# A change to a kernel

A Trainium2 kernel in raw Bass. Each change is traced through the code before it is run; then its result is given, and at the end why.

## The inputs

The reference program's inputs, by name, type and shape:

~~~text
x: float32 [4, 128, 128]
ctx_1024: float32 [4, 2048, 128]
mask_BxSxS2_bk1: bool [4, 128, 2048]
L0_xattn_Wq: float32 [128, 128]
L0_xattn_bq: float32 [128]
L0_xattn_Wk: float32 [128, 128]
L0_xattn_bk: float32 [128]
L0_xattn_Wv: float32 [128, 128]
L0_xattn_bv: float32 [128]
L0_xattn_Wo: float32 [128, 128]
L0_xattn_bo: float32 [128]
L0_attn_rms_w: float32 [128]
L0_attn_in_proj_w: float32 [128, 800]
L0_attn_in_proj_b: float32 [800]
L0_attn_conv_w: float32 [256, 4]
L0_attn_conv_b: float32 [256]
L0_attn_gate_w: float32 [256, 112]
L0_attn_gate_b: float32 [112]
L0_attn_log_dt_scale: float32 [16]
L0_attn_Q_w: float32 [256, 256]
L0_attn_readout_w: float32 [32, 256]
L0_attn_out_w: float32 [256, 128]
L0_attn_gn_w: float32 [256]
L0_attn_gn_b: float32 [256]
L0_attn_D_param: float32 [256]
L0_ffn_kernel: float32 [128, 128]
L0_ffn_bias: float32 [128]
L0_ffn_a: float32 [128, 16]
L0_ffn_b: float32 [16, 128]
~~~

## The kernel

This version passes the check below. Parts that the changes do not touch are left out, as marked.

~~~python
from contextlib import ExitStack
import concourse.bass as bass
from concourse import mybir
ALU = mybir.AluOpType
ACT = mybir.ActivationFunctionType
F32 = mybir.dt.float32
BF16 = mybir.dt.bfloat16
U8 = mybir.dt.uint8
U16 = mybir.dt.uint16
I32 = mybir.dt.int32
AX = mybir.AxisListType
P = 128
NB = 4
S = 128
DM = 128
NK = 2048
H = 16
DH = DM // H
BLK = 512
KT = BLK // P
TOK = NB * S
DI = 256
HD = DI // H
C = 4
NC = S // C
NPAIR = C * (C - 1) // 2
BIG = 1.0e30
SCALE = float(DH) ** -0.5
EPS_LN = 1e-5
EPS_RMS = 1e-6
GN = 16
LN2 = 0.6931471805599453
ONES_PAIR = 1.0 + 0x3F80 / 2.0 ** 23
NBLK = NK // BLK
UNITS = 2 * KT
ALL_MASKED = NB * (NK - BLK) // 2 * 0x0101
K_LEVEL = [0, 1, 2, 0, 1, 0]
Q_LEVEL = [0, 0, 0, 1, 1, 2]
NTERM = len(K_LEVEL)
MROW = NTERM * DH
VEC = {n: i for i, n in enumerate(
# ... lines 42 to 45 left out
NVEC = len(VEC)
def perceiver_kernel(nc, x, ctx_t, mask, wq, wk, wv, wo, vec, rows, ident, avg, heads, w_in, w_gate, w_q, w_read,
                     w_out, ffn_w, ffn_at, ffn_b, out):
    ctx = ExitStack()
    with ctx:
        def sb(name, shape, dt=F32):
            return ctx.enter_context(nc.sbuf_tensor(name, shape, dt))
        def pb(name, shape, dt=F32):
            return ctx.enter_context(nc.psum_tensor(name, shape, dt))
        def sem(name):
            return ctx.enter_context(nc.semaphore(name))
        scratch = nc.dram_tensor("scratch", [2 * DI + 2 * H + 9 * H, TOK], F32, kind="Internal").ap()
        ROW_K, ROW_Q, ROW_V, ROW_G = 0, DI, 2 * DI, 2 * DI + 2 * H
        ROW_N = ROW_G + 7 * H
        x_sb = sb("x_sb", [P, NB, DM])
        ctx_sb = sb("ctx_sb", [P, NB, BLK])
        mask_sb = sb("mask_sb", [P, NB, NK], U8)
# ... lines 63 to 99 left out
        q_stack = sb("q_stack", [P, H, TOK], BF16)
# ... lines 101 to 116 left out
        def chain_view(stack, half):
            flat = stack[:, :, :].rearrange("p h k -> p (h k)").bitcast(F32)
            return flat[:, 2048 * half:2048 * (half + 1)]
# ... lines 120 to 127 left out
        SLOT = C + 1
        NS = (NC + 1) * SLOT
# ... lines 130 to 132 left out
        def carve(n):
            at[0] += n
            return flat2[:, at[0] - n:at[0]]
# ... lines 136 to 179 left out
        T = dict(zip(names, room))
        ab, ee, uu, lnu, corr, sp = (pair(v_flat, 3 + i) for i in range(6))
# ... lines 182 to 207 left out
        some_open = sb("some_open", [P, 1])
        go_general = sb("go_general", [1, 1], I32)
# ... lines 210 to 217 left out
        SA = [pb(f"SA{i}", [P, BLK]) for i in range(2)]
        SB = [pb(f"SB{i}", [P, 2, BLK]) for i in range(2)]
        MI = pb("MI", [P, BLK])
        OT = pb("OT", [P, BLK])
        s_x, s_vec, s_id, s_wq, s_wk, s_wv, s_wo, s_rows = (sem(n) for n in (
            "s_x", "s_vec", "s_id", "s_wq", "s_wk", "s_wv", "s_wo", "s_rows"))
        s_ctx = [sem(f"s_ctx{i}") for i in range(2)]
        s_mask = sem("s_mask")
        s_mask_rest = sem("s_mask_rest")
# ... lines 227 to 231 left out
        ot_zeroed = sem("ot_zeroed")
# ... lines 233 to 245 left out
        k_done = sem("k_done")
        k_copied = sem("k_copied")
        k_split_done = sem("k_split_done")
        k_stacked = [sem(f"k_stacked{b}") for b in range(NB)]
        v_done = sem("v_done")
        v_copied = sem("v_copied")
        score_done = sem("score_done")
        max_done = sem("max_done")
        mneg_done = sem("mneg_done")
        mT_done = sem("mT_done")
        mT_copied = sem("mT_copied")
        m_stacked = sem("m_stacked")
        unit_scored = sem("unit_scored")
        unit_exp = sem("unit_exp")
        unit_pv = sem("unit_pv")
        o_copied = sem("o_copied")
        oT_done = sem("oT_done")
        attn_done = sem("attn_done")
        aT_done = sem("aT_done")
        aT_copied = sem("aT_copied")
        wo_done = sem("wo_done")
        x1_done = sem("x1_done")
        stored = sem("stored")
        act_done = sem("act_done")
        xb_done = sem("xb_done")
# ... lines 271 to 327 left out
        count_done = sem("count_done")
        flag_done = sem("flag_done")
# ... lines 330 to 353 left out
        rq_done = sem("rq_done")
        turn_done = sem("turn_done")
        chunks_done = sem("chunks_done")
        pool_retrieved = sem("pool_retrieved")
        norms_summed = sem("norms_summed")
        g_masked = sem("g_masked")
        g_fade_arg = sem("g_fade_arg")
        g_fade = sem("g_fade")
        g_merged = sem("g_merged")
        g_step = sem("g_step")
        dve_post = sem("dve_post")
        PRE = H // 2
        AHEAD_UNITS = 6
        def heads_of_unit(n):
            first = H + 2 * n + min(n, AHEAD_UNITS)
            return [h for h in range(first, first + (3 if n < AHEAD_UNITS else 2)) if h < NB * H]
        def col(name, n=P):
            return vec_sb[0:n, VEC[name]:VEC[name] + 1]
        kc = chunked(k_ch, C)
        qc = chunked(q_ch, C)
        g1 = pair_tmp[:, 0:HD * NC * 3].rearrange("p (d c j) -> p d c j", d=HD, j=3)
        inner_c = chunked(inner, C)
        tot = [tot_buf[:, NC * 2 * i:NC * 2 * (i + 1)].rearrange("p (a c) -> p a c", a=2) for i in range(2)]
        FIRST_CHUNKS = 8
        DVE_CHUNKS = 4
        POOL_CHUNKS = [(0, 8), (8, 8), (16, 8), (24, NC - DVE_CHUNKS - 24)]
        def retrieve(eng, run, settle, c0, n):
            cs = slice(c0, c0 + n)
# ... lines 382 to 397 left out
        def _(sp):
            sp.dma_start(x_sb[:, :, :], x.rearrange("b s d -> s b d")).then_inc(s_x, 16)
            sp.dma_start(wk_sb[:, :], wk).then_inc(s_wk, 16)
            sp.dma_start(ctx_sb[:, 0, :], ctx_t[0, :, NK - BLK:NK]).then_inc(s_ctx[0], 16)
            sp.dma_start(wq_sb[:, :], wq).then_inc(s_wq, 16)
            sp.dma_start(ctx_sb[:, 1:NB, :], ctx_t[1:NB, :, NK - BLK:NK].rearrange("b d k -> d b k")).then_inc(s_ctx[1], 16)
            sp.dma_start(wv_sb[:, :], wv).then_inc(s_wv, 16)
            sp.dma_start(rows_sb[:, :, :], rows).then_inc(s_rows, 16)
            sp.dma_start(wo_sb[:, :], wo).then_inc(s_wo, 16)
            for b in range(NB):
                sp.wait_ge(k_split_done, b + 1)
                sp.wait_ge(kst_filled if b else kst0_filled, b or 3)
                for t in range(NTERM):
                    sp.dma_start(k_stack[b][DH * t:DH * (t + 1), :, :], k_split[:, b, K_LEVEL[t], :])\
                      .then_inc(k_stacked[b], 16)
                if b == 0:
                    sp.wait_ge(q_split_done, 1)
                    sp.wait_ge(qst_filled, 1)
                    for t in range(NTERM // 2):
                        sp.dma_start(q_stack[DH * t:DH * (t + 1), :, :], q_split[:, Q_LEVEL[t], :]).then_inc(q_stacked_lo, 16)
                    sp.dma_start(mask_sb[:, :, 0:NK - BLK], mask.rearrange("b q k -> q b k")[:, :, 0:NK - BLK])\
                        .then_inc(s_mask_rest, 16)
            sp.wait_ge(flag_done, 1)
            with sp.If(sp.value_load(go_general[0:1, 0:1]) != 0):
                for b in range(NB):
                    sp.wait_ge(k_stacked[b], 16 * NTERM)
                sp.wait_ge(mask_ready, NB)
                with sp.Fori(0, NB) as b:
                    with sp.Fori(0, NBLK) as k:
                        n = b * NBLK + k
                        sp.wait_ge(g_merged, n + 1)
                        sp.dma_start(ctx_sb[:, 0, :], ctx_t[bass.ds(b, 1), :, bass.ds(k * BLK, BLK)]
                                     .rearrange("o d k -> d (o k)")).then_inc(g_ctx, 16)
                        sp.dma_start(mask_sb[:, 0, 0:BLK], mask[bass.ds(b, 1), :, bass.ds(k * BLK, BLK)]
# ... lines 432 to 436 left out
                        sp.wait_ge(mT_copied, n + 2)
                        sp.dma_start(q_cur[MROW:MROW + 3, :, :], m_t[:, 0, :]).then_inc(m_stacked, 16)
            with sp.Else():
                sp.nop()
            sp.nop()
            sp.wait_ge(x1_done, 1)
            for dst, src in ((w_in_sb[:, :], w_in), (w_gate_sb[:, :, :], w_gate), (w_q_sb[:, :, :], w_q),
                             (w_rd[:, :, :], w_read[0]), (w_rs[:, :, :], w_read[1]), (w_out_sb[:, :, :], w_out),
                             (fw_sb[:, :], ffn_w), (fat_sb[:, :], ffn_at), (fb_sb[:, :], ffn_b), (avg_sb[:, :], avg), (heads_sb[:, :, :], heads)):
                sp.dma_start(dst, src).then_inc(s_late, 16)
            sp.wait_ge(kp_copied, 2)
            sp.dma_start(scratch[ROW_K:ROW_K + DI, :].rearrange("(i p) t -> p i t", i=2), kq_rows[:, 0:2, :])\
# ... lines 449 to 492 left out
        def _(pool):
            pool.memset(q_stack[:, :, :].bitcast(F32), 0.0).then_inc(qst_filled, 1)
            pool.memset(v_ones[:, :, :, :, DH:DH + 1], 1.0).then_inc(v_ones_set, 1)
            pool.memset(k_stack[1][:, :, :].bitcast(F32), ONES_PAIR).then_inc(kst_filled, 1)
# ... lines 497 to 515 left out
            G = nc.gpsimd
# ... lines 517 to 523 left out
            for i in range(2):
                pool.wait_ge(kp_copied, i + 1)
                G.tensor_tensor(squares[:, i, :], kq_rows[:, i, :], kq_rows[:, i, :], ALU.mult).then_inc(squared, 1)
            pool.tensor_scalar(w_rs[:, :, :], w_rs[:, :, :], col("sgn"), 1.0, ALU.mult, ALU.mult).then_inc(wrs_done, 1)
            pool.wait_ge(k_loaded, 32)
            G.tensor_tensor(g1[:, :, :, 0:2], kc[:, :, :, 2:4], kc[:, :, :, 1:2].to_broadcast([P, HD, NC, 2]), ALU.mult)\
# ... lines 530 to 536 left out
            def run(ins):
                pool_n[0] += 1
                ins.then_inc(pool_done, 1)
            def settle():
                pool.wait_ge(pool_done, pool_n[0])
            def twist(re, im, dst, src, by, p0, p1):
                run(G.tensor_tensor(p0, src, by[0], ALU.mult))
                run(G.tensor_tensor(p1, src, by[1], ALU.mult))
                settle()
                run(G.tensor_tensor(re(dst), re(p0), im(p1), ALU.subtract))
                run(G.tensor_tensor(im(dst), im(p0), re(p1), ALU.add))
# ... lines 548 to 551 left out
            for r, off in enumerate((1, 2)):
                X, Y = inside[r % 2], inside[1 - r % 2]
# ... lines 554 to 563 left out
            while off < NC:
                X, Y = tot[r % 2], tot[1 - r % 2]
# ... lines 566 to 585 left out
            def product(dst, x0, x1_):
                run(G.tensor_tensor(T[dst][:, :], T[x0][:, :], T[x1_][:, :], ALU.mult))
                settle()
# ... lines 589 to 614 left out
        def _(act):
# ... lines 616 to 619 left out
            act.wait_ge(ln_var, 1)
            nc.scalar.activation(lnv[:, :], mv[:, :, 1], ACT.Ln, bias=col("eps_ln")).then_inc(act_done, 1)
            act.wait_ge(act_done, 1)
            nc.scalar.activation(rstd[:, :], lnv[:, :], ACT.Exp, scale=-0.5).then_inc(ln_rstd, 1)
            def k_evac(b):
                act.wait_ge(k_done, b + 1)
                src = SB[b // 2][:, b % 2, :]
                nc.scalar.activation(k_f[:, b, :], src, ACT.Identity, bias=col("bk")).then_inc(k_copied, 1)
                nc.scalar.activation(k_split[:, b, 0, :], src, ACT.Identity, bias=col("bk")).then_inc(k_copied, 1)
            act.wait_ge(xnT_done, 1)
            nc.scalar.activation(xn_t[:, :], MI[:, :], ACT.Copy).then_inc(xnT_copied, 1)
            k_evac(0)
            act.wait_ge(q_done, 1)
            nc.scalar.activation(q_f[:, :], SA[0][:, :], ACT.Identity, bias=col("bq")).then_inc(q_copied, 1)
            nc.scalar.activation(q_split[:, 0, :], SA[0][:, :], ACT.Identity, bias=col("bq")).then_inc(q_copied, 1)
            k_evac(1)
            mask_q = mask.rearrange("b q k -> q b k")
            act.dma_start(mask_sb[:, :, NK - BLK:NK], mask_q[:, :, NK - BLK:NK]).then_inc(s_mask, 16)
            k_evac(2)
            k_evac(3)
            def v_evac(b):
                act.wait_ge(v_done, b + 1)
                nc.scalar.activation(v_ones[:, b, :, :, 0:DH],
                                     SB[b // 2][:, b % 2, :].rearrange("p (t h d) -> p t h d", t=KT, h=H), ACT.Copy)\
                    .then_inc(v_copied, 1)
            act.wait_ge(v_ones_set, 1)
            for b in range(NB):
                v_evac(b)
            def m_evac(b, part=None):
                act.wait_ge(mT_done, b + 2 if b else part + 1)
                rows_ = 3 * H if b else 24
                nc.scalar.activation(m_t[0:rows_, b if part != 1 else NB, :], MI[0:rows_, 0:S // 2].bitcast(BF16), ACT.Copy)\
                    .then_inc(mT_copied, 1)
            def m_stack(b, part, src):
                act.dma_start(q_stack[MROW:MROW + 3, 8 * part:8 * part + 8, S * b:S * (b + 1)], src).then_inc(m_stacked, 16)
            act.wait_ge(s_mask_rest, 16)
            nc.scalar.activation(probs_flat.bitcast(BF16)[:, 0:NB * (NK - BLK) // 2].rearrange("p (b k) -> p b k", b=NB),
                                 mask_sb[:, :, 0:NK - BLK].bitcast(U16), ACT.Copy, accum_out=mask_sum[:, :])\
                .then_inc(sum_done, 1)
            def general_block(n):
                act.wait_ge(g_kproj, n + 1)
                for dst in (k_f[:, 0, :], k_split[:, 0, 0, :]):
                    nc.scalar.activation(dst, SB[0][:, 0, :], ACT.Identity, bias=col("bk")).then_inc(g_kcopied, 1)
                act.wait_ge(g_fade_arg, n + 1)
                nc.scalar.activation(fade[:, :], fade_arg[:, :], ACT.Exp, scale=SCALE).then_inc(g_fade, 1)
                act.wait_ge(mT_done, n + 2)
                nc.scalar.activation(m_t[:, 0, :], MI[0:3 * H, 0:S], ACT.Copy).then_inc(mT_copied, 1)
                for u in range(UNITS):
                    act.wait_ge(unit_scored, n * UNITS + u + 1)
                    if u >= 2:
                        act.wait_ge(unit_pv, n * UNITS + u - 1)
                    nc.scalar.activation(probs[:, u % 2, :, :],
                                         SB[u % 2][:, :, :].rearrange("p a (c s) -> p (a c) s", c=4),
                                         ACT.Exp, scale=SCALE).then_inc(unit_exp, 1)
                act.wait_ge(unit_pv, n * UNITS + UNITS)
                nc.scalar.activation(o_sb[:, 0, :], OT[:, :], ACT.Copy).then_inc(o_copied, 1)
            m_evac(0, 0)
            act.wait_ge(flag_done, 1)
            with act.If(act.value_load(go_general[0:1, 0:1]) != 0):
                with act.Fori(0, NB) as b:
# ... lines 680 to 683 left out
            with act.Else():
                act.wait_ge(mT_copied, 1)
                m_stack(0, 0, m_t[0:24, 0, :])
                for n in range(8 * NB):
# ... lines 688 to 691 left out
                    nc.scalar.activation(probs[:, n % 3, :, :], SB[n % 2][:, :, :].rearrange("p a (c s) -> p (a c) s", c=4),
                                         ACT.Exp, scale=SCALE).then_inc(unit_exp, 1)
                    if u == 0 and b >= 1:
                        act.wait_ge(unit_pv, n)
                        nc.scalar.activation(o_sb[:, (b - 1) % 2, :], OT[:, :], ACT.Copy).then_inc(o_copied, 1)
                    if u == 2 and b >= 1:
                        act.wait_ge(aT_done, b)
                        nc.scalar.activation(attn_t[:, (b - 1) % 2, :], MI[:, 0:S], ACT.Copy).then_inc(aT_copied, 1)
                    if n == 1:
                        m_evac(0, 1)
                        act.wait_ge(mT_copied, 2)
                        m_stack(0, 1, m_t[0:24, NB, :])
                    if u == (5 if b else 6) and b + 1 < NB:
                        m_evac(b + 1)
                        act.wait_ge(mT_copied, b + 3)
                        for part in range(2):
                            m_stack(b + 1, part, m_t[24 * part:24 * part + 24, b + 1, :])
                act.wait_ge(unit_pv, 8 * NB)
                nc.scalar.activation(o_sb[:, (NB - 1) % 2, :], OT[:, :], ACT.Copy).then_inc(o_copied, 1)
                act.wait_ge(aT_done, NB)
                nc.scalar.activation(attn_t[:, (NB - 1) % 2, :], MI[:, 0:S], ACT.Copy).then_inc(aT_copied, 1)
            act.nop()
            def root_recip(dst, tmp, src, eps, ready, value, done, scale=1.0):
                act.wait_ge(ready, value)
                n = act_n[0] = act_n[0] + 1
                nc.scalar.activation(tmp, src, ACT.Ln, bias=eps, scale=scale).then_inc(act_done, 1)
                act.wait_ge(act_done, n)
                nc.scalar.activation(dst, tmp, ACT.Exp, scale=-0.5).then_inc(done, 1)
# ... lines 720 to 723 left out
            act.wait_ge(xnT_done, 2)
            nc.scalar.activation(xr_t[:, :], MI[:, :], ACT.Copy, scale=col("rms")).then_inc(xnT_copied, 1)
            act.wait_ge(pad_zeroed, 1)
            for i in range(2):
                act.wait_ge(xg_done, i + 1)
                nc.scalar.activation(xg[:, i, :, 3:], SB[0][:, i, :].rearrange("p (b t) -> p b t", b=NB), ACT.Identity,
                                     bias=col(f"xg_b{i}")).then_inc(xg_copied, 1)
            for i in range(2):
                act.wait_ge(kp_done, i + 1)
                nc.scalar.activation(kq_rows[:, i, :], SB[1][:, i, :], ACT.Identity, bias=col(f"k_b{i}")).then_inc(kp_copied, 1)
            act.wait_ge(vp_done, 1)
            nc.scalar.activation(v_rows, SA[0][0:2 * H, :], ACT.Identity, bias=col("v_b", 2 * H)).then_inc(vp_copied, 1)
            for i in range(2):
                act.wait_ge(conv_done, i + 1)
                nc.scalar.activation(sigc[:, i, :], conv[:, i, :], ACT.Sigmoid).then_inc(sigc_done, 1)
            for i in range(2):
                act.wait_ge(z_done, i + 1)
                nc.scalar.activation(sigz[:, i, :], (SA[1], OT)[i][:, :], ACT.Sigmoid, bias=col(f"z_b{i}"))\
                    .then_inc(sigz_done, 1)
            def root_of_norm(y, tmp, src):
                nc.scalar.activation(tmp, src, ACT.Ln, scale=2.0 ** 30, bias=col("norm_floor")).then_inc(act_done, 1)
                act_n[0] += 1
                act.wait_ge(act_done, act_n[0])
                return nc.scalar.activation(y, tmp, ACT.Exp, scale=-0.5, bias=col("root_back"))
            act.wait_ge(norms_summed, 1)
            nc.scalar.activation(knorm_rows, SB[1][0:H, 0, :], ACT.Copy).then_inc(norm_copied, 1)
            act.wait_ge(gate_done, 1)
            nc.scalar.activation(g_rows, MI[0:7 * H, :], ACT.Identity, bias=col("gate_b", 7 * H)).then_inc(gate_copied, 1)
            for i in range(2):
                act.wait_ge(qp_done, i + 1)
# ... lines 754 to 761 left out
            nc.scalar.activation(ee[:, :, :], ab[:, :, :], ACT.Exp, scale=-1.0).then_inc(exp_g, 1)
            nc.scalar.activation(elds[:, :], col("log_dt"), ACT.Exp).then_inc(exp_g, 1)
            act.wait_ge(knorm_loaded, 32)
            root_of_norm(T["nrm"][:, :], T["lnk"][:, :], T["nk"][:, :]).then_inc(kroot_done, 1)
# ... lines 766 to 804 left out
        def _(dve):
            count = [0]
            dve_done = dve_early
            def step(ins):
                count[0] += 1
                ins.then_inc(dve_done, 1)
            def link(ins):
                step(ins)
                dve.wait_ge(dve_done, count[0])
            def sharpen(y, x, tmp):
                dve.wait_ge(dve_done, count[0])
                link(nc.vector.tensor_tensor(tmp, x, y, ALU.mult))
                link(nc.vector.scalar_tensor_tensor(tmp, tmp, -0.5, y, ALU.mult, ALU.mult))
                link(nc.vector.scalar_tensor_tensor(y, tmp, 1.5, y, ALU.add, ALU.mult))
            nc.vector.memset(OT[:, :], 0.0).then_inc(ot_zeroed, 1)
            k0_filler = k_stack[0][:, :, :].rearrange("p h k -> p (h k)").bitcast(F32)
            nc.vector.memset(k0_filler[:, 0:1024], ONES_PAIR).then_inc(kst0_filled, 1)
# ... lines 822 to 840 left out
            def k_levels(b):
                dve.wait_ge(k_copied, 2 * b + 2)
                link(nc.vector.tensor_tensor(k_r[:, :], k_f[:, b, :], k_split[:, b, 0, :], ALU.subtract))
                link(nc.vector.tensor_copy(k_split[:, b, 1, :], k_r[:, :]))
                nc.vector.tensor_tensor(k_split[:, b, 2, :], k_r[:, :], k_split[:, b, 1, :], ALU.subtract)\
                    .then_inc(k_split_done, 1)
                dve.wait_ge(k_split_done, b + 1)
# ... lines 848 to 856 left out
            for b in range(1, NB):
                k_levels(b)
            def head_max(n):
                b, h = divmod(n, H)
                dve.wait_ge(score_done, n + 1)
                if h == 0:
                    dve.wait_ge(mask_ready, b + 1)
                if n >= 2:
                    dve.wait_ge(max_done, n - 1)
                nc.vector.tensor_tensor_reduce(junk[:, n % 2, :], SA[n % 2][:, :], mask_neg[:, b, :], 1.0, -3.0e38,
                                               ALU.add, ALU.max, mx[:, b, h:h + 1]).then_inc(max_done, 1)
            def negate_max(b, part=None):
                dve.wait_ge(max_done, H * b + (H if part is None else 8 * part + 8))
                f = slice(0, 2) if part is None else slice(part, part + 1)
                hs = slice(8 * f.start, 8 * f.stop)
                halves = lambda v: v[:, hs].rearrange("p (f h) -> p f h", h=8)
                level = [m_split[:, b, :].rearrange("p (f l h) -> p f l h", f=2, l=3)[:, f, i, :] for i in range(3)]
                link(nc.vector.tensor_scalar(mflag[:, hs], mx[:, b, hs], -0.5 * BIG, 2.0 * BIG, ALU.is_lt, ALU.mult))
                link(nc.vector.scalar_tensor_tensor(mneg[:, hs], mx[:, b, hs], -1.0, mflag[:, hs], ALU.mult, ALU.subtract))
                link(nc.vector.tensor_copy(level[0], halves(mneg)))
                link(nc.vector.tensor_tensor(halves(mrest), halves(mneg), level[0], ALU.subtract))
                link(nc.vector.tensor_copy(level[1], halves(mrest)))
                nc.vector.tensor_tensor(level[2], halves(mrest), level[1], ALU.subtract).then_inc(mneg_done, 1)
                dve.wait_ge(mneg_done, b + 2 if b else part + 1)
            def normalise(b):
                dve.wait_ge(oT_done, b + 1)
                o_v = MI[:, :].rearrange("p (h e) -> p h e", h=H)
                link(nc.vector.reciprocal(rden[:, :].rearrange("p (h e) -> p h e", e=1), o_v[:, :, DH:DH + 1]))
                link(nc.vector.tensor_tensor(attn[:, b % 2, :].rearrange("p (h d) -> p h d", h=H), o_v[:, :, 0:DH],
                                             rden[:, :].rearrange("p (h e) -> p h e", e=1).to_broadcast([P, H, DH]),
                                             ALU.mult))
                nc.vector.tensor_tensor(attn[:, b % 2, :], attn[:, b % 2, :], rows_sb[:, 0, :], ALU.add).then_inc(attn_done, 1)
            def residual(b):
                dve.wait_ge(wo_done, b + 1)
                dve.wait_ge(xb_done, NB)
                nc.vector.tensor_tensor(x1[:, b, :], MI[:, 0:DM], xb[:, b, :], ALU.add).then_inc(x1_done, 1)
            for h in range(4):
                head_max(h)
            dve.wait_ge(sum_done, 1)
            nc.vector.tensor_scalar(some_open[:, :], mask_sum[:, :], float(ALL_MASKED), None, ALU.is_lt).then_inc(open_done, 1)
            for h in range(4, 6):
                head_max(h)
            dve.wait_ge(count_done, 1)
            nc.vector.tensor_copy(go_general[:, :], MI[0:1, 0:1]).then_inc(flag_done, 1)
            for h in range(6, PRE):
                head_max(h)
            negate_max(0, 0)
            dve.wait_ge(s_rows, 16)
            V = nc.vector
            def general_block(n):
                dve.wait_ge(g_merged, n + 1)
                dve.wait_ge(g_kcopied, 2 * n + 2)
                g_n = n * 15
                V.tensor_tensor(k_r[:, :], k_f[:, 0, :], k_split[:, 0, 0, :], ALU.subtract).then_inc(g_step, 1)
                dve.wait_ge(g_step, g_n + 1)
                V.tensor_copy(k_split[:, 0, 1, :], k_r[:, :]).then_inc(g_step, 1)
                dve.wait_ge(g_step, g_n + 2)
                V.tensor_tensor(k_split[:, 0, 2, :], k_r[:, :], k_split[:, 0, 1, :], ALU.subtract).then_inc(g_ksplit, 1)
                dve.wait_ge(g_vproj, n + 1)
                V.tensor_tensor(v_ones[:, 0, :, :, 0:DH], MI[:, :].rearrange("p (t h d) -> p t h d", t=KT, h=H),
                                rows_sb[:, 0, :].rearrange("p (o h d) -> p o h d", o=1, h=H).to_broadcast([P, KT, H, DH]),
                                ALU.add).then_inc(g_vcopied, 1)
                dve.wait_ge(g_mask, 16 * n + 16)
                V.tensor_scalar(mask_neg[:, 0, :], mask_sb[:, 0, 0:BLK], -BIG, None, ALU.mult).then_inc(g_step, 1)
                V.tensor_scalar(mask_bf[:, 0, :], mask_sb[:, 0, 0:BLK], 1.0, None, ALU.mult).then_inc(g_maskset, 1)
                dve.wait_ge(g_step, g_n + 3)
                for h in range(H):
                    dve.wait_ge(score_done, n * H + (PRE + h + 1))
                    if h >= 2:
                        dve.wait_ge(max_done, n * H + (PRE + h - 1))
                    masked = probs_flat[:, BLK * (h % 2):BLK * (h % 2) + BLK]
                    V.tensor_tensor(masked, SA[h % 2][:, :], mask_neg[:, 0, :], ALU.add).then_inc(g_masked, 1)
                    dve.wait_ge(g_masked, n * H + h + 1)
                    V.tensor_reduce(m_blk[:, h:h + 1], masked, AX.X, ALU.max).then_inc(max_done, 1)
                dve.wait_ge(max_done, n * H + (H + PRE))
                V.tensor_tensor(m_new[:, :], m_blk[:, :], m_run[:, :], ALU.max).then_inc(g_step, 1)
                dve.wait_ge(g_step, g_n + 4)
                V.tensor_tensor(fade_arg[:, :], m_run[:, :], m_new[:, :], ALU.subtract).then_inc(g_fade_arg, 1)
                dve.wait_ge(g_fade_arg, n + 1)
                V.tensor_copy(m_run[:, :], m_new[:, :]).then_inc(g_step, 1)
                V.tensor_scalar(mflag[:, :], m_new[:, :], -0.5 * BIG, 2.0 * BIG, ALU.is_lt, ALU.mult).then_inc(g_step, 1)
                dve.wait_ge(g_step, g_n + 6)
                V.scalar_tensor_tensor(mneg[:, :], m_new[:, :], -1.0, mflag[:, :], ALU.mult, ALU.subtract).then_inc(g_step, 1)
                dve.wait_ge(g_step, g_n + 7)
                V.tensor_copy(m_split[:, 0, 0:H], mneg[:, :]).then_inc(g_step, 1)
                dve.wait_ge(g_step, g_n + 8)
                V.tensor_tensor(mrest[:, :], mneg[:, :], m_split[:, 0, 0:H], ALU.subtract).then_inc(g_step, 1)
                dve.wait_ge(g_step, g_n + 9)
                V.tensor_copy(m_split[:, 0, H:2 * H], mrest[:, :]).then_inc(g_step, 1)
                dve.wait_ge(g_step, g_n + 10)
                V.tensor_tensor(m_split[:, 0, 2 * H:3 * H], mrest[:, :], m_split[:, 0, H:2 * H], ALU.subtract).then_inc(mneg_done, 1)
                dve.wait_ge(g_fade, n + 1)
                V.tensor_tensor(o_run[:, :, :], o_run[:, :, :], fade[:, :].rearrange("p (h e) -> p h e", e=1)
                                .to_broadcast([P, H, DH + 1]), ALU.mult).then_inc(g_step, 1)
                dve.wait_ge(g_step, g_n + 11)
                dve.wait_ge(oT_done, n + 1)
                V.tensor_tensor(o_run[:, :, :], o_run[:, :, :], MI[:, :].rearrange("p (h e) -> p h e", h=H)[:, :, 0:DH + 1],
                                ALU.add).then_inc(g_step, 4)
                dve.wait_ge(g_step, g_n + 15)
                V.tensor_copy(m_blk[:, :], m_new[:, :]).then_inc(g_merged, 1)
            with dve.If(dve.value_load(go_general[0:1, 0:1]) != 0):
# ... lines 958 to 966 left out
                with dve.Fori(0, NB) as b:
                    V.tensor_copy(q_cur, q_stack[:, :, bass.ds(b * S, S)]).then_inc(g_q, 1)
                    V.tensor_copy(q_raw, q_stack[:, :, bass.ds(b * S, S)]).then_inc(g_q, 1)
                    with dve.Fori(0, NBLK) as k:
                        dve.wait_ge(g_q, 4 * b + 4)
# ... lines 972 to 976 left out
                                    rden[:, :].rearrange("p (h e) -> p h e", e=1).to_broadcast([P, H, DH]),
                                    ALU.mult).then_inc(attn_done, 1)
                    dve.wait_ge(wo_done, b + 1)
                    V.tensor_tensor(x1[:, bass.ds(b, 1), :].rearrange("p o d -> p (o d)"), MI[:, 0:DM],
                                    xb[:, bass.ds(b, 1), :].rearrange("p o d -> p (o d)"), ALU.add).then_inc(x1_done, 1)
                    dve.wait_ge(x1_done, b + 1)
                    V.memset(m_run[:, :], -3.0e38).then_inc(g_q, 1)
                    V.memset(o_run[:, :, :], 0.0).then_inc(g_q, 1)
            with dve.Else():
                for b in range(NB):
                    for u in range(8):
                        if b == 0 and u == 0:
                            for h in range(PRE, H):
                                head_max(h)
                            negate_max(0, 1)
                        for h in heads_of_unit(8 * b + u):
                            head_max(h)
                        if u == 1 and b >= 1:
                            normalise(b - 1)
                        if u == 3 and b >= 1:
                            residual(b - 1)
                        if b + 1 < NB and u == (4 if b else 5):
                            negate_max(b + 1)
                normalise(NB - 1)
                residual(NB - 1)
            dve.nop()
            count[0] = 0
            dve_done = dve_post
            def need(n):
                dve.wait_ge(dve_done, n)
            def run(ins):
                step(ins)
                return count[0]
            def moments(nth):
                for b in range(NB):
                    a = run(V.bn_stats(stats[:, b, :], x_src[:, b, :]))
                need(a)
                for b in range(NB):
                    a = V.bn_aggr(mv[:, b, :], stats[:, b, :])
                    if b < NB - 1:
                        step(a)
                a.then_inc(ln_var, 1)
                dve.wait_ge(ln_var, nth)
# ... lines 1020 to 1062 left out
            def tt(o, x0, x1_, op):
                return run(V.tensor_tensor(o, x0, x1_, op))
# ... lines 1065 to 1116 left out
            need(a)
            V.tensor_scalar(t("ratio"), t("t3"), 1.0e-16, 1.0, ALU.max, ALU.min).then_inc(ratio_done, 1)
            need(b_)
            V.tensor_tensor(t("nsq"), t("t2"), t("flag"), ALU.add).then_inc(nsq_done, 1)
# ... lines 1121 to 1284 left out
        def _(pe):
            def k_project(b):
                pe.wait_ge(s_ctx[min(b, 1)], 16)
                nc.tensor.matmul(SB[b // 2][:, b % 2, :], wk_sb[:, :], ctx_sb[:, b, :], start=True, stop=True)\
                    .then_inc(k_done, 1)
            def v_project(b, dst):
                for t in range(KT):
                    last = nc.tensor.matmul(dst[:, P * t:P * (t + 1)], ctx_sb[:, b, P * t:P * (t + 1)], wv_sb[:, :],
                                            start=True, stop=True)
                last.then_inc(v_done, 1)
# ... lines 1295 to 1308 left out
            for b in range(NB):
                pe.wait_ge(k_copied, 2 * b + 2)
                v_project(b, SB[b // 2][:, b % 2, :])
            def score(n):
                b, h = divmod(n, H)
                if h == 0:
                    pe.wait_ge(k_stacked[b], 16 * NTERM)
                if n == 0:
                    pe.wait_ge(q_stacked, 16 * (NTERM // 2))
                    pe.wait_ge(q_stacked_lo, 16 * (NTERM // 2))
                if n >= 2:
                    pe.wait_ge(max_done, n - 1)
                nc.tensor.matmul(SA[n % 2][:, :], q_stack[:, h, S * b:S * (b + 1)], k_stack[b][:, h, :],
                                 start=True, stop=True).then_inc(score_done, 1)
            def turn_max(b, part=None):
                pe.wait_ge(mneg_done, b + 2 if b else part + 1)
                if b >= 2:
                    pe.wait_ge(x1_done, b - 1)
                if b == 0:
                    pe.wait_ge(xnT_copied, 1)
                if b == 0 and part == 1:
                    pe.wait_ge(mT_copied, 1)
                columns = slice(0, 3 * H) if b else slice(24 * part, 24 * part + 24)
                rows_ = 3 * H if b else 24
                nc.tensor.transpose(MI[0:rows_, 0:S // 2].bitcast(BF16), m_split[:, b, columns], id_bf[:, :])\
                    .then_inc(mT_done, 1)
            def unit(n, todo):
                b, u = divmod(n, 8)
                half, t = divmod(u, KT)
                if n < 8 * NB:
                    if n < 2:
                        pe.wait_ge(v_copied, 2 * n + 2)
                    if u == 0:
                        pe.wait_ge(m_stacked, 32 * b + 32 if b else 16)
                        pe.wait_ge(mask_ready, b + 1)
                        pe.wait_ge(consts_ready, 4)
                    if n == KT:
                        pe.wait_ge(m_stacked, 32)
                    if n >= 2:
                        pe.wait_ge(unit_exp, n - 1)
                    for g in range(2):
                        for j in range(4):
                            h = 8 * half + 4 * g + j
                            nc.tensor.matmul(SB[n % 2][:, g, S * j:S * (j + 1)], k_stack[b][:, h, P * t:P * (t + 1)],
                                             q_stack[:, h, S * b:S * (b + 1)], start=(j == 0), stop=False,
                                             skip_group_check=True)
                        last = nc.tensor.matmul(SB[n % 2][:, g, :], mask_bf[:, b, P * t:P * (t + 1)],
                                                neg_id4[:, :, :].rearrange("p a s -> p (a s)"), start=False, stop=True,
                                                skip_group_check=True)
                        if g == 0 and u > 0 and todo:
                            score(todo[0])
                    last.then_inc(unit_scored, 1)
                if n >= 1:
                    b, u = divmod(n - 1, 8)
                    half, t = divmod(u, KT)
                    pe.wait_ge(unit_exp, n)
                    if u == 0:
                        if b == 0:
                            pe.wait_ge(ot_zeroed, 1)
                        else:
                            pe.wait_ge(o_copied, b)
                    for i in range(8):
                        h = 8 * half + i
                        g, j = divmod(h, 4)
                        last = nc.tensor.matmul(OT[32 * j:32 * j + DH + 1, S * g:S * (g + 1)], v_ones[:, b, t, h, :],
                                                probs[:, (n - 1) % 3, i, :], start=(t == 0 and g == 0),
                                                stop=(t == KT - 1), skip_group_check=True)
                    last.then_inc(unit_pv, 1)
                for h in todo[0 if n % 8 == 0 else 1:]:
                    score(h)
            def turn_out(b):
                pe.wait_ge(o_copied, b + 1)
                if b >= 1:
                    pe.wait_ge(x1_done, b)
                pe.wait_ge(mT_copied, b + 2)
                for g in range(4):
                    last = nc.tensor.transpose(MI[:, S * g:S * (g + 1)], o_sb[:, b % 2, S * g:S * (g + 1)], id_sb[:, :])
                last.then_inc(oT_done, 1)
            def turn_attn(b):
                pe.wait_ge(attn_done, b + 1)
                nc.tensor.transpose(MI[:, 0:S], attn[:, b % 2, :], id_sb[:, :]).then_inc(aT_done, 1)
            def project_out(b):
                pe.wait_ge(aT_copied, b + 1)
                pe.wait_ge(s_wo, 16)
                nc.tensor.matmul(MI[:, 0:DM], attn_t[:, b % 2, :], wo_sb[:, :], start=True, stop=True).then_inc(wo_done, 1)
            MM = nc.tensor.matmul
            for h in range(6):
                score(h)
            pe.wait_ge(open_done, 1)
            MM(MI[0:1, 0:1], some_open[:, :], col("one"), start=True, stop=True).then_inc(count_done, 1)
            for h in range(6, PRE):
                score(h)
            pe.wait_ge(flag_done, 1)
            turn_max(0, 0)
            def general_block(n):
                pe.wait_ge(g_ctx, 16 * n + 16)
                MM(SB[0][:, 0, :], wk_sb[:, :], ctx_sb[:, 0, :], start=True, stop=True).then_inc(g_kproj, 1)
                for t in range(KT):
                    last = MM(MI[:, P * t:P * (t + 1)], ctx_sb[:, 0, P * t:P * (t + 1)], wv_sb[:, :], start=True, stop=True)
                last.then_inc(g_vproj, 1)
                pe.wait_ge(g_kstacked, n * (16 * NTERM) + 16 * NTERM)
                for h in range(H):
                    if h >= 2:
                        pe.wait_ge(max_done, n * H + (PRE + h - 1))
                    MM(SA[h % 2][:, :], q_raw[:, h, :], k_stack[0][:, h, :], start=True, stop=True).then_inc(score_done, 1)
                pe.wait_ge(mneg_done, n + 2)
                pe.wait_ge(g_vcopied, n + 1)
                MM(MI[0:3 * H, 0:S], m_split[:, 0, :], id_bf[:, :], start=True, stop=True).then_inc(mT_done, 1)
                pe.wait_ge(m_stacked, 16 * n + 16)
                pe.wait_ge(g_maskset, n + 1)
                def values(u):
                    t, half = divmod(u, 2)
                    pe.wait_ge(unit_exp, n * UNITS + u + 1)
                    for i in range(8):
                        g, j = divmod(8 * half + i, 4)
                        last = MM(OT[32 * j:32 * j + DH + 1, S * g:S * (g + 1)], v_ones[:, 0, t, 8 * half + i, :],
                                  probs[:, u % 2, i, :], start=(t == 0 and g == 0), stop=(t == KT - 1),
                                  skip_group_check=True)
                    last.then_inc(unit_pv, 1)
                for u in range(UNITS):
                    t, half = divmod(u, 2)
                    if u >= 2:
                        pe.wait_ge(unit_exp, n * UNITS + u - 1)
                    for g in range(2):
                        for j in range(4):
                            h = 8 * half + 4 * g + j
                            MM(SB[u % 2][:, g, S * j:S * (j + 1)], k_stack[0][:, h, P * t:P * (t + 1)], q_cur[:, h, :],
                               start=(j == 0), stop=False, skip_group_check=True)
                        last = MM(SB[u % 2][:, g, :], mask_bf[:, 0, P * t:P * (t + 1)],
                                  neg_id4[:, :, :].rearrange("p a s -> p (a s)"), start=False, stop=True,
                                  skip_group_check=True)
                    last.then_inc(unit_scored, 1)
                    if u >= 1:
                        values(u - 1)
                values(UNITS - 1)
                pe.wait_ge(o_copied, n + 1)
                for g in range(4):
                    last = nc.tensor.transpose(MI[:, S * g:S * (g + 1)], o_sb[:, 0, S * g:S * (g + 1)], id_sb[:, :])
                last.then_inc(oT_done, 1)
            pe.wait_ge(flag_done, 1)
            with pe.If(pe.value_load(go_general[0:1, 0:1]) != 0):
                pe.wait_ge(v_copied, NB)
                pe.wait_ge(mT_copied, 1)
                pe.wait_ge(max_done, PRE)
                pe.wait_ge(ot_zeroed, 1)
                pe.wait_ge(consts_ready, 4)
                pe.wait_ge(s_wo, 16)
                with pe.Fori(0, NB) as b:
                    with pe.Fori(0, NBLK) as k:
                        pe.wait_ge(g_q, 4 * b + 4)
                        general_block(b * NBLK + k)
                    pe.wait_ge(attn_done, 2 * b + 2)
                    nc.tensor.transpose(MI[:, 0:S], attn[:, 0, :], id_sb[:, :]).then_inc(aT_done, 1)
                    pe.wait_ge(aT_copied, b + 1)
                    MM(MI[:, 0:DM], attn_t[:, 0, :], wo_sb[:, :], start=True, stop=True).then_inc(wo_done, 1)
            with pe.Else():
                for b in range(NB):
                    for u in range(8):
                        n = 8 * b + u
                        if n == 0:
                            for h in range(PRE, H):
                                score(h)
                        unit(n, heads_of_unit(n))
                        if n == 1:
                            turn_max(0, 1)
                        if b >= 1:
                            if u == 0:
                                turn_out(b - 1)
                            if u == 2:
                                turn_attn(b - 1)
                            if u == 3:
                                project_out(b - 1)
                        if b + 1 < NB and u == (5 if b else 6):
                            turn_max(b + 1)
                unit(8 * NB, [])
                turn_out(NB - 1)
                turn_attn(NB - 1)
                project_out(NB - 1)
            pe.nop()
            pe.wait_ge(x1_done, NB)
            for b in range(NB):
                pe.wait_ge(xn_ready, NB + b + 1)
                last = nc.tensor.transpose(MI[:, S * b:S * (b + 1)], xr[:, b, :], id_sb[:, :])
            last.then_inc(xnT_done, 1)
            pe.wait_ge(s_late, 176)
            pe.wait_ge(xnT_copied, 2)
            for i in range(2):
                MM(SB[0][:, i, :], w_in_sb[:, DI + P * i:DI + P * (i + 1)], xr_t[:, :], start=True, stop=True).then_inc(xg_done, 1)
            for i in range(2):
                MM(SB[1][:, i, :], w_in_sb[:, 2 * DI + P * i:2 * DI + P * (i + 1)], xr_t[:, :], start=True, stop=True)\
                    .then_inc(kp_done, 1)
            MM(SA[0][0:2 * H, :], w_in_sb[:, 3 * DI:3 * DI + 2 * H], xr_t[:, :], start=True, stop=True).then_inc(vp_done, 1)
            MM(SA[1][:, :], w_in_sb[:, 0:P], xr_t[:, :], start=True, stop=True).then_inc(z_done, 1)
            MM(OT[:, :], w_in_sb[:, P:2 * P], xr_t[:, :], start=True, stop=True).then_inc(z_done, 1)
            pe.wait_ge(kp_copied, 2)
            MM(SB[1][:, 1, 0:DM], fat_sb[:, :], fb_sb[:, :], start=True, stop=True).then_inc(ab_mm_done, 1)
            for i in range(2):
                pe.wait_ge(squared, 0 + i + 1)
# ... lines 1507 to 1532 left out
            pe.wait_ge(gate_copied, 1)
            MM(MI[:, 0:8], avg_sb[:, :], gmv[:, :, 0], start=True, stop=True).then_inc(gm_done, 1)
            pe.wait_ge(gdv_done, 1)
            MM(MI[:, 8:16], avg_sb[:, :], gdv[:, :], start=True, stop=True).then_inc(gv_done, 1)
            for i in range(2):
                pe.wait_ge(y2_done, i + 1)
# ... lines 1539 to 1550 left out
INPUTS = ["x", "ctx_t", "mask", "wq", "wk", "wv", "wo", "vec", "rows", "ident", "avg", "heads", "w_in", "w_gate", "w_q",
          "w_read", "w_out", "ffn_w", "ffn_at", "ffn_b"]
def kernel(**inputs):
# ... lines 1554 to 1559 left out
    def put(name, v):
        cols[name][:v.shape[0], 0] = v
# ... lines 1562 to 1578 left out
    put("log_dt", np.tile(a["L0_attn_log_dt_scale"], 8))
    put("freq", np.tile((f32(1.0) / f32(10000.0) ** (np.arange(H, dtype=f32) / f32(H))).astype(f32), 8))
# ... lines 1581 to 1615 left out
    aps = [nc.dram_tensor(f"in_{k}", v.shape, mybir.dt.from_np(v.dtype), kind="ExternalInput").ap()
           for k, v in arrays.items()]
    out = nc.dram_tensor("out", (NB, S, DM), F32, kind="ExternalOutput").ap()
# ... lines 1619 to 1622 left out
~~~

## The check

Each version is built for the chip and then run in the instruction-level simulator with its race detector on. The run must end, and the outputs must be finite and agree with the reference within bounds. A version can fail by a data race, a semaphore race, a deadlock, NaN or inf, wrong values, a read of memory that it has not written, or a refusal by the build. The simulator fills memory that was never written with NaN and refuses most reads of bytes that still belong to an earlier tile.

## Change 1, to the kernel above

~~~diff
--- before.py
+++ after.py
@@ -255,6 +255,7 @@
         mT_done = sem("mT_done")
         mT_copied = sem("mT_copied")
         m_stacked = sem("m_stacked")
+        m_stacked_hi = sem("m_stacked_hi")
         unit_scored = sem("unit_scored")
         unit_exp = sem("unit_exp")
         unit_pv = sem("unit_pv")
@@ -363,10 +364,15 @@
         g_step = sem("g_step")
         dve_post = sem("dve_post")
         PRE = H // 2
-        AHEAD_UNITS = 6
+        FIRST = 13
+        AHEAD_UNITS = 4
         def heads_of_unit(n):
-            first = H + 2 * n + min(n, AHEAD_UNITS)
-            return [h for h in range(first, first + (3 if n < AHEAD_UNITS else 2)) if h < NB * H]
+            if n == 0:
+                return range(FIRST, H)
+            if n <= AHEAD_UNITS:
+                return range(H + 4 * (n - 1), H + 4 * n)
+            first = H + 4 * AHEAD_UNITS + 2 * (n - AHEAD_UNITS - 1)
+            return range(min(first, NB * H), min(first + 2, NB * H))
         def col(name, n=P):
             return vec_sb[0:n, VEC[name]:VEC[name] + 1]
         kc = chunked(k_ch, C)
@@ -415,8 +421,6 @@
                     sp.wait_ge(qst_filled, 1)
                     for t in range(NTERM // 2):
                         sp.dma_start(q_stack[DH * t:DH * (t + 1), :, :], q_split[:, Q_LEVEL[t], :]).then_inc(q_stacked_lo, 16)
-                    sp.dma_start(mask_sb[:, :, 0:NK - BLK], mask.rearrange("b q k -> q b k")[:, :, 0:NK - BLK])\
-                        .then_inc(s_mask_rest, 16)
             sp.wait_ge(flag_done, 1)
             with sp.If(sp.value_load(go_general[0:1, 0:1]) != 0):
                 for b in range(NB):
@@ -635,6 +639,7 @@
             k_evac(1)
             mask_q = mask.rearrange("b q k -> q b k")
             act.dma_start(mask_sb[:, :, NK - BLK:NK], mask_q[:, :, NK - BLK:NK]).then_inc(s_mask, 16)
+            act.dma_start(mask_sb[:, :, 0:NK - BLK], mask_q[:, :, 0:NK - BLK]).then_inc(s_mask_rest, 16)
             k_evac(2)
             k_evac(3)
             def v_evac(b):
@@ -651,7 +656,8 @@
                 nc.scalar.activation(m_t[0:rows_, b if part != 1 else NB, :], MI[0:rows_, 0:S // 2].bitcast(BF16), ACT.Copy)\
                     .then_inc(mT_copied, 1)
             def m_stack(b, part, src):
-                act.dma_start(q_stack[MROW:MROW + 3, 8 * part:8 * part + 8, S * b:S * (b + 1)], src).then_inc(m_stacked, 16)
+                act.dma_start(q_stack[MROW:MROW + 3, 8 * part:8 * part + 8, S * b:S * (b + 1)], src)\
+                    .then_inc(m_stacked_hi if part else m_stacked, 16)
             act.wait_ge(s_mask_rest, 16)
             nc.scalar.activation(probs_flat.bitcast(BF16)[:, 0:NB * (NK - BLK) // 2].rearrange("p (b k) -> p b k", b=NB),
                                  mask_sb[:, :, 0:NK - BLK].bitcast(U16), ACT.Copy, accum_out=mask_sum[:, :])\
@@ -701,7 +707,7 @@
                         m_evac(0, 1)
                         act.wait_ge(mT_copied, 2)
                         m_stack(0, 1, m_t[0:24, NB, :])
-                    if u == (5 if b else 6) and b + 1 < NB:
+                    if u == 5 and b + 1 < NB:
                         m_evac(b + 1)
                         act.wait_ge(mT_copied, b + 3)
                         for part in range(2):
@@ -890,18 +896,16 @@
                 dve.wait_ge(wo_done, b + 1)
                 dve.wait_ge(xb_done, NB)
                 nc.vector.tensor_tensor(x1[:, b, :], MI[:, 0:DM], xb[:, b, :], ALU.add).then_inc(x1_done, 1)
-            for h in range(4):
+            for h in range(PRE - 1):
                 head_max(h)
             dve.wait_ge(sum_done, 1)
             nc.vector.tensor_scalar(some_open[:, :], mask_sum[:, :], float(ALL_MASKED), None, ALU.is_lt).then_inc(open_done, 1)
-            for h in range(4, 6):
-                head_max(h)
+            head_max(PRE - 1)
+            negate_max(0, 0)
             dve.wait_ge(count_done, 1)
-            nc.vector.tensor_copy(go_general[:, :], MI[0:1, 0:1]).then_inc(flag_done, 1)
-            for h in range(6, PRE):
-                head_max(h)
-            negate_max(0, 0)
+            nc.vector.tensor_copy(go_general[:, :], OT[0:1, 0:1]).then_inc(flag_done, 1)
             dve.wait_ge(s_rows, 16)
+            dve.wait_ge(flag_done, 1)
             V = nc.vector
             def general_block(n):
                 dve.wait_ge(g_merged, n + 1)
@@ -986,16 +990,17 @@
                 for b in range(NB):
                     for u in range(8):
                         if b == 0 and u == 0:
-                            for h in range(PRE, H):
+                            for h in range(PRE, FIRST):
                                 head_max(h)
-                            negate_max(0, 1)
                         for h in heads_of_unit(8 * b + u):
                             head_max(h)
+                        if b == 0 and u == 0:
+                            negate_max(0, 1)
                         if u == 1 and b >= 1:
                             normalise(b - 1)
                         if u == 3 and b >= 1:
                             residual(b - 1)
-                        if b + 1 < NB and u == (4 if b else 5):
+                        if b + 1 < NB and u == 4:
                             negate_max(b + 1)
                 normalise(NB - 1)
                 residual(NB - 1)
@@ -1339,11 +1344,11 @@
                     if n < 2:
                         pe.wait_ge(v_copied, 2 * n + 2)
                     if u == 0:
-                        pe.wait_ge(m_stacked, 32 * b + 32 if b else 16)
+                        pe.wait_ge(m_stacked, 16 * b + 16)
                         pe.wait_ge(mask_ready, b + 1)
                         pe.wait_ge(consts_ready, 4)
-                    if n == KT:
-                        pe.wait_ge(m_stacked, 32)
+                    if u == KT:
+                        pe.wait_ge(m_stacked_hi, 16 * b + 16)
                     if n >= 2:
                         pe.wait_ge(unit_exp, n - 1)
                     for g in range(2):
@@ -1373,8 +1378,10 @@
                         last = nc.tensor.matmul(OT[32 * j:32 * j + DH + 1, S * g:S * (g + 1)], v_ones[:, b, t, h, :],
                                                 probs[:, (n - 1) % 3, i, :], start=(t == 0 and g == 0),
                                                 stop=(t == KT - 1), skip_group_check=True)
+                        if i == 3 and n % 8 and len(todo) > 2:
+                            score(todo[1])
                     last.then_inc(unit_pv, 1)
-                for h in todo[0 if n % 8 == 0 else 1:]:
+                for h in todo[0 if n % 8 == 0 else 1 + (len(todo) > 2):]:
                     score(h)
             def turn_out(b):
                 pe.wait_ge(o_copied, b + 1)
@@ -1392,13 +1399,11 @@
                 pe.wait_ge(s_wo, 16)
                 nc.tensor.matmul(MI[:, 0:DM], attn_t[:, b % 2, :], wo_sb[:, :], start=True, stop=True).then_inc(wo_done, 1)
             MM = nc.tensor.matmul
-            for h in range(6):
+            for h in range(PRE):
                 score(h)
+            pe.wait_ge(ot_zeroed, 1)
             pe.wait_ge(open_done, 1)
-            MM(MI[0:1, 0:1], some_open[:, :], col("one"), start=True, stop=True).then_inc(count_done, 1)
-            for h in range(6, PRE):
-                score(h)
-            pe.wait_ge(flag_done, 1)
+            MM(OT[0:1, 0:1], some_open[:, :], col("one"), start=True, stop=True).then_inc(count_done, 1)
             turn_max(0, 0)
             def general_block(n):
                 pe.wait_ge(g_ctx, 16 * n + 16)
@@ -1466,7 +1471,7 @@
                     for u in range(8):
                         n = 8 * b + u
                         if n == 0:
-                            for h in range(PRE, H):
+                            for h in range(PRE, FIRST):
                                 score(h)
                         unit(n, heads_of_unit(n))
                         if n == 1:
@@ -1478,7 +1483,7 @@
                                 turn_attn(b - 1)
                             if u == 3:
                                 project_out(b - 1)
-                        if b + 1 < NB and u == (5 if b else 6):
+                        if b + 1 < NB and u == 5:
                             turn_max(b + 1)
                 unit(8 * NB, [])
                 turn_out(NB - 1)
~~~

### Trace

1. Hunks in order.
- New semaphore `m_stacked_hi`.
- `heads_of_unit` rewritten, `FIRST = 13`, `AHEAD_UNITS = 4`.
- SP loses the `s_mask_rest` DMA, ACT gains it.
- `m_stack` part 1 increments `m_stacked_hi`.
- ACT `m_evac(b + 1)` at `u == 5` for all b.
- DVE prologue reordered; flag read from `OT[0:1, 0:1]`; new `flag_done` wait.
- DVE Else: heads 8..12, then unit heads, then `negate_max(0, 1)`; `negate_max(b + 1)` at `u == 4`.
- PE waits on `m_stacked`, `m_stacked_hi`; an extra `score` inside the PV loop; tail slice changed.
- PE prologue: count matmul into OT, `flag_done` wait before `turn_max(0, 0)` removed; `turn_max(b + 1)` at `u == 5`.

2. Head lists. n=0: 13..15. n=1: 16..19, n=2: 20..23, n=3: 24..27, n=4: 28..31. n=5: first = 32 + 0, so 32,33. General n≥5: first = 32 + 2(n−5). n=12: 46,47. n=20: 62,63. n≥21: first ≥ 64, range(64, 64) is empty. All 64 heads, contiguous.

3. Does PE score each head once and in order? n=0: `u > 0` false, no PV, tail `todo[0:]` gives 13,14,15. n=1..4 (four heads): `todo[0]` at g=0, `todo[1]` at i=3, tail `todo[2:]`. n=5 (two heads): `todo[0]`, tail `todo[1:]`. n=8, 16: u=0, `n % 8` false, tail `todo[0:]`. n=32: `todo` is `[]`, the slice `[0:]` is empty. A `range` slices and is falsy when empty. `score_done` counts in the order DVE's `head_max` waits for. The extra score writes SA, not OT, so the OT accumulation bits are untouched; its `pe.wait_ge(max_done, n - 1)` guards the SA bank.

4. Are the maxima complete before each negate? `negate_max(1)` at n=4 waits `max_done ≥ 32`; head 31 is in n=4. `negate_max(2)` at n=12 waits 48; head 47 is in n=12. `negate_max(3)` at n=20 waits 64; head 63 is in n=20. `negate_max(0, 1)` waits 16, after 8..12 and 13..15. `mneg_done` sequence: 1, 2, 3, 4, 5, matching `b + 2 if b else part + 1`.

5. Deadlock in the prologue? PE: scores 0..7 need `max_done ≥ 6`; DVE does heads 0..6 without the flag. DVE waits `sum_done`; ACT reaches the sum after `v_evac`, and `v_project` precedes the scores on PE. `open_done` follows, PE issues the count matmul, `turn_max(0, 0)` waits `mneg_done ≥ 1`, which DVE gives after `head_max(7)`. DVE then meets `count_done`, already issued. No cycle.

6. Count in OT. Writer order: DVE memset, `pe.wait_ge(ot_zeroed, 1)`, matmul, `dve.wait_ge(count_done, 1)`, copy. The next PE write to OT is PV inside the branch, after `pe.wait_ge(flag_done, 1)`. The copy reads one PSUM input on VectorE, legal. The removed `flag_done` wait protected the flag in MI against the transpose; the flag has left MI. ACT's `m_evac(0, 0)` reads MI while DVE reads OT: different banks. Does the count survive into results? The first PV matmul (h=0, t=0, g=0, `start=True`) writes `OT[0:9, 0:128]`. The Trainium skill, page PSUM — Partial Sum Buffer, states that such a matmul clears the bits of the bank on its quadrant and overwrites its own elements, so element [0,0] is replaced. The general path has the same start condition and the same first target.

7. DVE's `value_load(go_general)` now follows its own copy closely; `dve.wait_ge(flag_done, 1)` orders it.

8. The moved mask DMA writes `mask_sb[:, :, 0:1536]`, disjoint from the `s_mask` DMA, on its own semaphore; the reader waits `s_mask_rest ≥ 16`. The sum can now run earlier and writes `probs_flat`; on ACT it still follows `v_evac(3)`. The definition of `probs_flat` is left out.

9. Stacking semaphores. `m_stacked` gets one DMA per b, `m_stacked_hi` one per b; waits 16, 32, 48, 64 at n=0, 8, 16, 24 and n=4, 12, 20, 28. Half 1 (heads 8..15) is first read by units at u=4, behind the hi wait. Can two DMAs be in flight on one semaphore, the hazard in the Trainium skill page DMA: Bandwidth & Descriptors? `m_stacked` b+1 is issued after `mT_done` from `turn_max(b + 1)` at n=8b+5, after PE's wait at n=8b. Hi for b=1: `turn_max(1)` at n=5 follows the hi wait at n=4. Each DMA is issued only after the previous count was awaited. The general path keeps `m_stacked` alone, 16 per block.

10. Do scores read `q_stack` while `m_stack` writes rows 48..50? `score` reads all partitions of `q_stack[:, h, S*b:...]`. `m_stack(0, 0)` writes heads 0..7, scored before `mneg_done` 1. Heads 8..15 of b=0 are a different column range. `m_stack(0, 1)` comes after `max_done ≥ 16`. `m_stack(b + 1, ·)` comes after all 16 maxima of b+1 through `mneg_done`, `mT_done`, `mT_copied`. Scores of b+2 read other token columns.

11. MI around the earlier `turn_max(1)` at n=5. The previous MI user is ACT's `m_evac(0, 1)`, and `turn_max(1)` has no `mT_copied` wait of its own. PE unit 4 waits `m_stacked_hi ≥ 16`; that DMA was issued after `act.wait_ge(mT_copied, 2)`, so the read is complete. Next MI writer `turn_out(0)` waits `o_copied ≥ 1` and `mT_copied ≥ 2`; unit 8 precedes it and waits `m_stacked ≥ 32`, issued after `mT_copied ≥ 3`. For b=1: `turn_out(1)` follows unit 16's `m_stacked ≥ 48`, issued after `mT_copied ≥ 4`. `turn_max(2)` waits `x1_done ≥ 1`.

12. Deadlock in the steady loop? PE unit 0 waits `m_stacked ≥ 16` from ACT after the flag; scores 8..12 before it need DVE's heads only. n=1: `score(16)` waits `k_stacked[1]` and `max_done ≥ 15`; `score(18)` waits 17, which DVE gives after `negate_max(0, 1)`, needing no PE work. `turn_max(0, 1)` follows unit 1; ACT at n=1 does exp 1 and then waits `mT_done ≥ 2`. ACT at n=5 waits `mT_done ≥ 3` after exp 5; PE reaches `turn_max(1)` after unit 5, needing `unit_exp ≥ 5` and `score(33)` with `max_done ≥ 32`; DVE's `negate_max(1)` needs only head 31. n=9: DVE `normalise(0)` follows heads 40,41 and waits `oT_done`, from `turn_out(0)` after unit 8. n=11: `residual(0)` follows heads 44,45 and waits `project_out(0)` after unit 11; `score(45)` needs `max_done ≥ 44`, available. ACT lines 688 to 691 are left out. `head_max(16)` waits `mask_ready ≥ 2`, whose producer is left out.

13. Weighing. No fault appears in the printed lines. The riskiest new access is `turn_max(1)` writing MI after ACT's `m_evac(0, 1)`, closed by `pe.wait_ge(m_stacked_hi, 16 * b + 16)` at n=4; next is the count in OT, closed by `ot_zeroed`, `count_done` and `flag_done`. The version should pass.

Verdict before the run: it passes the check (chance of passing: 80 in 100).

### Result

The version passed the check.

## Why change 1 passed

A near version failed with a data race:

~~~text
RaceCondition: Single-core race (core 0)
READ(go_general) without proper synchronization with prior op WRITE(go_general) which is DVE instruction #64, but this READ is only synchronized with DVE instructions through #63.
Prior Instruction I-874 : DVE TensorCopy wait:S[count_done]>=1 out=[dt.int32@go_general_set:[[1, 1], [1, 1]]] in=[dt.float32@OT_set:[[512, 1], [1, 1]]]  update:S[flag_done]++1
Current Instruction I-877 : DVE TensorLoad wait:S[s_rows]>=16 out=[R[DVE_tmp_load_go_general_876]] in=[dt.int32@go_general_set:[[1, 1], [1, 1]]] 
~~~

From that version to this one:

~~~diff
--- before.py
+++ after.py
@@ -906,4 +906,5 @@
             nc.vector.tensor_copy(go_general[:, :], OT[0:1, 0:1]).then_inc(flag_done, 1)
             dve.wait_ge(s_rows, 16)
+            dve.wait_ge(flag_done, 1)
             V = nc.vector
             def general_block(n):
~~~

The tightest spot is the flag on VectorE. `nc.vector.tensor_copy(go_general[:, :], OT[0:1, 0:1]).then_inc(flag_done, 1)` writes it, and `dve.value_load(go_general[0:1, 0:1])` reads it on the same engine.

In the original kernel `negate_max(0, 0)` came after the copy, and its `link` and `mneg_done` waits on later VectorE instructions covered the write. The change moves `negate_max(0, 0)` ahead of the copy, which in the near version leaves only `dve.wait_ge(s_rows, 16)` in between, a wait on a DMA.

The near version shows the result: I-874 writes `go_general` as DVE instruction #64, and I-877 reads it carrying only `wait:S[s_rows]>=16`, synchronized through #63. That #63 is likely the last instruction of `negate_max(0, 0)`; the message does not name it.

The rule comes from the message: a read must be synchronized with the earlier write, even on one engine. The Trainium skill, page VectorE: DVE Perf Modes, agrees: consecutive VectorE operations without a semaphore can read stale data on trn2; a register load is not among its measured cases.

The added `dve.wait_ge(flag_done, 1)` is met only by the copy's own increment, so the load follows the write. Without it a stale flag could send VectorE down a different branch from the other engines on the chip (not run).

The trace in hindsight. The forecast was right. Step 7 decided it, naming `dve.wait_ge(flag_done, 1)` as the order between the copy and the load, though without saying that moving `negate_max(0, 0)` had removed the old cover. Step 13 ranked the MI write first; the near run failed on the flag instead.



Step 8 rested on the left-out definition of `probs_flat`, and step 12 on left-out ACT loop lines and the left-out producer of `mask_ready`. The pass settles these doubts for the simulator run only.

To carry over. When VectorE instructions are reordered so that a write moves next to a `value_load` of the same bytes, check which wait covered that write before, and that a wait that covers the write, or an explicit drain, now stands before the load.
